# A change to a kernel

A Trainium2 kernel in Tile. Each change is traced through the code before it is run; then its result is given, and at the end why.

## The inputs

The reference program's inputs, by name, type and shape:

~~~text
x: float32 [16, 1024, 256]
adj: float32 [16, 1024, 1024]
L0_gnn_W_w: float32 [256, 256]
L0_gnn_W_b: float32 [256]
L0_gnn_a_w: float32 [512]
L0_gnn_a_b: float32 [1]
L1_gnn_weight: float32 [256, 256]
L1_gnn_bias: float32 [256]
L2_gnn_W_ioux: float32 [512, 256]
L2_gnn_b_ioux: float32 [512]
L2_gnn_W_iouh: float32 [512, 256]
L2_gnn_b_iouh: float32 [512]
L2_gnn_W_coux: float32 [256, 256]
L2_gnn_b_coux: float32 [256]
L2_gnn_W_couh: float32 [256, 256]
L2_gnn_b_couh: float32 [256]
L3_gnn_epsilon: float32 []
L3_gnn_W1: float32 [256, 1024]
L3_gnn_b1: float32 [1024]
L3_gnn_rms_weight: float32 [1024]
L3_gnn_W2: float32 [1024, 256]
L3_gnn_b2: float32 [256]
~~~

## The kernel

This version passes the check below. Parts that the changes do not touch are left out, as marked.

~~~python
from collections import deque
from contextlib import ExitStack
import concourse.bass as bass
import concourse.tile as tile
from concourse import mybir
from concourse.masks import make_identity
from concourse._compat import with_exitstack
F32 = mybir.dt.float32
AF = mybir.ActivationFunctionType
ALU = mybir.AluOpType
AX = mybir.AxisListType
PSUM = bass.MemoryType.PSUM
DRAM = bass.MemoryType.DRAM
P = 128
B, N, D, H = 16, 1024, 256, 1024
NT = N // P
DC = D // P
HC = H // P
S = 16
NS = P // S
G2 = 2
GB = B // G2
GR = GB * S
KS = (1, 1, 2, 2, 2, 2, 2, 5)
BASES = (1, 1, 2, 2, 2, 2, 2, 4)
LN_EPS = 1e-5
RMS_EPS = 1e-6
DEG_EPS = 1e-5
def bcast_row(ap, n):
    return bass.AP(tensor=ap.tensor, offset=ap.offset, ap=[[0, P], [1, n]])
@with_exitstack
def gnn_stack(ctx: ExitStack, tc: tile.TileContext, a: dict, out: bass.AP):
    nc = tc.nc
    const = ctx.enter_context(tc.tile_pool(name="const", bufs=1))
    dram = ctx.enter_context(tc.tile_pool(name="dram", bufs=1, space=DRAM))
    ident = const.tile([P, P], F32, name="ident")
    make_identity(nc, ident)
    ones = const.tile([P, P], F32, name="ones")
    nc.vector.memset(ones, 1.0)
    mhalf = const.tile([P, 1], F32, name="mhalf")
    nc.vector.memset(mhalf, -0.5)
    x2_d = dram.tile([B, N, D], F32, name="x2_d")
    he_d = dram.tile([B, N, D], F32, name="he_d")
    heT_d = dram.tile([B, P, DC, N], F32, name="heT_d")
    hn_d = dram.tile([B, N, D], F32, name="hn_d")
    hs_d = [[dram.tile([GB * P, D], F32, name=f"hs{t}_{g}_d") for g in range(G2)] for t in range(NT)]
    near_d = dram.tile([NT * B * P, P + S], F32, name="near_d")
    next_d = dram.tile([B, NT - 1, P, P - S], F32, name="next_d")
    order_d = dram.tile([2, NT, NS, B, S], mybir.dt.int32, name="order_d")
    step = const.tile([P, P], F32, name="step")
    nc.gpsimd.iota(step, pattern=[[1, P]], base=0, channel_multiplier=0, allow_small_or_imprecise_dtypes=True)
    place = const.tile([P, NT * B], F32, name="place")
    dinv = const.tile([P, B, NT], F32, name="dinv")
    def rows(ap):
        return ap.rearrange("(t p) d -> p t d", p=P)
    def inv_sqrt(pool, src, eps, shape, name, mul=1.0):
        t = pool.tile(shape, F32, name=name + "_v")
        if mul == 1.0:
            nc.vector.tensor_scalar(t, src, eps, None, op0=ALU.add)
        else:
            nc.vector.tensor_scalar(t, src, mul, eps, op0=ALU.mult, op1=ALU.add)
        r = pool.tile(shape, F32, name=name)
        nc.gpsimd.tensor_tensor(r, t, mhalf.to_broadcast(shape), ALU.pow)
        return r
    def ln_relu(small, big, x):
        mv = small.tile([P, NT, 2], F32, name="mv")
        for t in range(NT):
            st = small.tile([P, 6], F32, name="st", bufs=4)
            nc.vector.bn_stats(st, x[:, t])
            nc.vector.bn_aggr(mv[:, t], st)
        rs = inv_sqrt(small, mv[:, :, 1], LN_EPS, [P, NT], "rs")
        h = big.tile([P, NT, D], F32, name="h", bufs=2)
        for t in range(NT):
            nc.vector.tensor_scalar(h[:, t], x[:, t], mv[:, t, 0:1], rs[:, t : t + 1],
                                    op0=ALU.subtract, op1=ALU.mult)
            nc.scalar.activation(h[:, t], h[:, t], AF.Relu)
        return h
    base_d = dram.tile([B, P, DC, P], F32, name="base_d")
    more = [const.tile([1, N // S], mybir.dt.int32, name=f"more{k}") for k in range(2)]
    def orders(pool, psum):
        def piece(j0):
            nz = pool.tile([P, S, P], F32, name="ad")
            for t in range(NT):
                nc.sync.dma_start(nz[t * B : (t + 1) * B], a["adj"][:, t * P + j0 : t * P + j0 + S, t * P : (t + 1) * P])
            nc.vector.tensor_scalar(nz[:, :, j0:], nz[:, :, j0:], 0.0, 2.0, op0=ALU.not_equal, op1=ALU.mult)
            return nz
        def tile_(name, n=P):
            return pool.tile([P, n], F32, name="o_" + name)
        chain = tile_("chain")
        nc.vector.memset(chain, 1.0)
        for j0 in range(0, P, S):
            nz = piece(j0)
            for j in range(j0, min(j0 + S, P - 1)):
                nc.vector.scalar_tensor_tensor(chain[:, j + 1 :], nz[:, j - j0, j + 1 :], chain[:, j : j + 1],
                                               chain[:, j + 1 :], op0=ALU.mult, op1=ALU.max)
            yield
        key = tile_("key")
        nc.vector.tensor_scalar(key, step, 1 / 256, 1.0, op0=ALU.mult, op1=ALU.add)
        nc.vector.tensor_mul(key, key, chain)
        junk = tile_("junk")
        pos = tile_("pos")
        for i in range(P):
            nc.vector.scalar_tensor_tensor(junk, key, key[:, i : i + 1], ones, op0=ALU.is_lt, op1=ALU.mult,
                                           accum_out=pos[:, i : i + 1])
            if i % 32 == 31:
                yield
        pt = psum.tile([P, 512], F32, name="pt")
        nc.tensor.transpose(pt[:, :P], pos, ident)
        nc.vector.tensor_copy(place, pt[:, :P])
        yield
        node = tile_("key")
        for p in range(P):
            nc.vector.scalar_tensor_tensor(junk, pos, float(p), step, op0=ALU.is_equal, op1=ALU.mult,
                                           accum_out=node[:, p : p + 1])
            if p % 32 == 31:
                yield
        first = tile_("first", 2)
        nc.gpsimd.iota(first[:, :1], pattern=[[0, 1]], base=0, channel_multiplier=P, allow_small_or_imprecise_dtypes=True)
        of8 = tile_("of8", GB)
        nc.vector.tensor_reduce(of8, ident.rearrange("p (q r) -> p r q", r=GB), AX.X, ALU.add)
        nc.vector.scalar_tensor_tensor(junk[:, :GB], step[:, :GB], float(P), of8, op0=ALU.mult, op1=ALU.mult,
                                       accum_out=first[:, 1:])
        for k in range(2):
            table = pool.tile([P, P], mybir.dt.int32, name="o_table")
            nc.vector.tensor_scalar(junk, node, first[:, k : k + 1], None, op0=ALU.add)
            nc.vector.tensor_copy(table, junk)
            for t in range(NT):
                nc.sync.dma_start(order_d[k, t].rearrange("s b i -> b s i"),
                                  table[t * B : (t + 1) * B].rearrange("b (s i) -> b s i", i=S))
        yield
        sub = tile_("sub")
        nc.vector.memset(sub, 0.0)
        for s in range(1, NS):
            nc.vector.scalar_tensor_tensor(sub, pos, float(s * S), sub, op0=ALU.is_ge, op1=ALU.add)
        nc.vector.memset(chain, 1.0)
        for j0 in range(0, P, S):
            nz = piece(j0)
            for j in range(j0, min(j0 + S, P - 1)):
                row = nz[:, j - j0, j + 1 :]
                nc.vector.scalar_tensor_tensor(row, sub[:, j + 1 :], sub[:, j : j + 1], row, op0=ALU.is_equal, op1=ALU.mult)
                nc.vector.scalar_tensor_tensor(chain[:, j + 1 :], row, chain[:, j : j + 1], chain[:, j + 1 :],
                                               op0=ALU.mult, op1=ALU.max)
            yield
        top = tile_("top", NS)
        for s in range(NS):
            nc.vector.scalar_tensor_tensor(junk, sub, float(s), chain, op0=ALU.is_equal, op1=ALU.mult)
            nc.vector.tensor_reduce(top[:, s : s + 1], junk, AX.X, ALU.max)
        most = pool.tile([1, NS, NT], F32, name="o_most")
        for s0 in range(0, NS, 4):
            pt = psum.tile([P, 512], F32, name="pt")
            for s in range(4):
                nc.tensor.transpose(pt[:1, s * P : (s + 1) * P], top[:, s0 + s : s0 + s + 1], ident)
            nc.vector.tensor_reduce(most[:, s0 : s0 + 4].rearrange("o s t -> o (s t)"),
                                    pt[:1].rearrange("o (q b) -> o q b", b=B), AX.X, ALU.max)
        need = pool.tile([1, NS, NT], F32, name="o_need")
        nc.vector.memset(need, 1.0)
        for k in range(1, S):
            nc.vector.scalar_tensor_tensor(need, most, 2.0 ** k, need, op0=ALU.is_ge, op1=ALU.add)
        for k in range(2):
            left = pool.tile([1, NT, NS], F32, name="o_left")
            for s in range(NS):
                nc.vector.tensor_scalar(left[:, :, s], need[:, s], float(KS[s] + k), 0.0, op0=ALU.subtract, op1=ALU.max)
            nc.vector.tensor_copy(more[k], left.rearrange("o t s -> o (t s)"))
        yield
    def layers_0_1():
        with ExitStack() as st:
            wp = st.enter_context(tc.tile_pool(name="w01", bufs=1))
            big = st.enter_context(tc.tile_pool(name="big01", bufs=1))
            small = st.enter_context(tc.tile_pool(name="small01", bufs=2))
            psum = st.enter_context(tc.tile_pool(name="psum01", bufs=2, space=PSUM))
            w0 = wp.tile([P, DC, D], F32, name="w0")
            nc.sync.dma_start(w0, a["W_wT"].rearrange("(c p) e -> p c e", p=P))
            w1 = wp.tile([P, DC, D], F32, name="w1")
            nc.sync.dma_start(w1, a["weight"].rearrange("(c p) e -> p c e", p=P))
            vec = {}
            for name, n in (("W_b", D), ("bias", D)):
                vec[name] = wp.tile([P, n], F32, name=name + "_sb")
                nc.sync.dma_start(vec[name], bcast_row(a[name], n))
            we = big.tile([P, DC, D + 1], F32, name="ad")
            nc.sync.dma_start(we[:, :, :D], a["W_w"].rearrange("(c p) d -> p c d", p=P))
            a2 = wp.tile([P, DC], F32, name="a2")
            with nc.allow_non_contiguous_dma(reason="two vectors, once"):
                nc.sync.dma_start(we[:, :, D], a["W_b"].rearrange("(c p) -> p c", p=P))
                nc.sync.dma_start(a2, a["a_w"][D:].rearrange("(c p) -> p c", p=P))
            pv = psum.tile([P, D + 1], F32, name="pmm")
            for c in range(DC):
                nc.tensor.matmul(pv, a2[:, c : c + 1].to_broadcast([P, P]), we[:, c], start=c == 0, stop=c == DC - 1)
            v = wp.tile([P, D + 1], F32, name="v")
            nc.vector.tensor_copy(v, pv)
            gs = [wp.tile([P, NT, 32], F32, name=f"gs{i}") for i in range(2)]
            for g in gs:
                nc.vector.memset(g, 0.0)
                nc.vector.memset(g[:, :, 1:2], 1.0)
            sel = wp.tile([P, 2], F32, name="sel")
            nc.vector.tensor_reduce(sel, ident.rearrange("p (q r) -> p r q", r=32)[:, :2], AX.X, ALU.add)
            def stats(x):
                mv = small.tile([P, NT, 2], F32, name="mv")
                for t in range(NT):
                    s6 = small.tile([P, 6], F32, name="s6", bufs=4)
                    nc.vector.bn_stats(s6, x[:, t])
                    nc.vector.bn_aggr(mv[:, t], s6)
                rs = inv_sqrt(small, mv[:, :, 1], LN_EPS, [P, NT], "rs")
                return mv, rs
            def normed(x, scale, mv, name, bufs):
                shift = small.tile([P, NT], F32, name="shift")
                nc.vector.scalar_tensor_tensor(shift, mv[:, :, 0], -1.0, scale, op0=ALU.mult, op1=ALU.mult)
                h = big.tile([P, NT, D], F32, name=name, bufs=bufs)
                for t in range(NT):
                    nc.scalar.activation(h[:, t], x[:, t], AF.Relu, bias=shift[:, t : t + 1], scale=scale[:, t : t + 1])
                return h
            def sums(at, h, ag):
                def part(n0, c):
                    pa = psum.tile([P, 512], F32, name="pa")
                    for mt in range(NT):
                        nc.tensor.matmul(pa, h[:, mt, c * P : (c + 1) * P], at[n0 // 512][:, mt],
                                         start=mt == 0, stop=mt == NT - 1)
                    if c == 0:
                        nc.scalar.copy(ag[:, c, n0 : n0 + 512], pa)
                    else:
                        nc.vector.tensor_copy(ag[:, c, n0 : n0 + 512], pa)
                return [lambda n0=n0, c=c: part(n0, c) for n0 in (0, 512) for c in range(DC)]
            at, x, q, g, h1, h2, dis = {}, {}, {}, {}, {}, {}, {}
            def load(b):
                x[b] = big.tile([P, NT, D], F32, name="x", bufs=3)
                nc.sync.dma_start(x[b], rows(a["x"][b]))
                at[b] = []
                load_half(b)
            def load_half(b):
                n0 = 512 * len(at[b])
                half = big.tile([P, NT, 512], F32, name="at", bufs=5)
                for t in range(0, NT, 4):
                    nc.sync.dma_start(half[:, t : t + 4], rows(a["adjT"][b])[:, t : t + 4, n0 : n0 + 512])
                at[b].append(half)
            def prepare(b):
                mv, rs = stats(x[b])
                yield
                q[b] = big.tile([P, NT, D], F32, name="q")
                f = small.tile([P, NT], F32, name="f")
                for t in range(NT):
                    nc.vector.tensor_scalar(q[b][:, t], x[b][:, t], mv[:, t, 0:1], 0.0, op0=ALU.subtract, op1=ALU.max)
                    junk = small.tile([P, D], F32, name="junk", bufs=1)
                    nc.vector.scalar_tensor_tensor(junk, q[b][:, t], rs[:, t : t + 1], v[:, :D],
                                                   op0=ALU.mult, op1=ALU.mult, accum_out=f[:, t : t + 1])
                    nc.gpsimd.tensor_tensor(x[b][:, t], x[b][:, t], vec["W_b"], ALU.add)
                g[b] = gs[b % 2]
                nc.scalar.activation(g[b][:, :, 0], f, AF.Exp, bias=v[:, D : D + 1])
                yield
                rg = small.tile([P, NT], F32, name="rg")
                nc.vector.tensor_mul(rg, rs, g[b][:, :, 0])
                for t in range(NT):
                    nc.scalar.activation(q[b][:, t], q[b][:, t], AF.Copy, scale=rg[:, t : t + 1])
                yield
            def layer_0(b, between):
                ds = big.tile([P, N], F32, name="ds")
                for n0 in (0, 512):
                    pd = psum.tile([P, 512], F32, name="pd")
# ... lines 257 to 261 left out
                ag = big.tile([P, DC, N], F32, name="ag", bufs=2)
# ... lines 263 to 266 left out
                pn = psum.tile([P, NT, 2], F32, name="pmm")
                for nt in range(NT):
                    nc.tensor.matmul(pn[:, nt], ds[:, nt * P : (nt + 1) * P], sel, start=True, stop=True)
                rc = small.tile([P, NT], F32, name="rc")
                nc.vector.reciprocal(rc, pn[:, :, 0])
                deg = small.tile([P, NT], F32, name="deg")
                nc.vector.tensor_copy(deg, pn[:, :, 1])
                for nt in range(NT):
                    po = psum.tile([P, D], F32, name="pmm")
                    for c in range(DC):
                        nc.tensor.matmul(po, ag[:, c, nt * P : (nt + 1) * P], w0[:, c], start=c == 0, stop=c == DC - 1)
                    nc.vector.scalar_tensor_tensor(x[b][:, nt], po, rc[:, nt : nt + 1], x[b][:, nt],
                                                   op0=ALU.mult, op1=ALU.add)
                dis[b] = inv_sqrt(small, deg, DEG_EPS, [P, NT], "dis")
                zero = small.tile([P, NT], F32, name="zero")
                nc.vector.tensor_scalar(zero, deg, 0.0, None, op0=ALU.is_equal)
                safe = small.tile([P, NT], F32, name="safe")
                nc.vector.tensor_add(safe, deg, zero)
                nc.vector.reciprocal(safe, safe)
                nc.vector.tensor_scalar(zero, zero, -1.0, 1.0, op0=ALU.mult, op1=ALU.add)
                nc.vector.tensor_mul(dinv[:, b], safe, zero)
            def reshape(b):
                mv, rs = stats(x[b])
                rd = small.tile([P, NT], F32, name="rd")
                nc.vector.tensor_mul(rd, rs, dis[b])
                h1[b] = normed(x[b], rd, mv, "h1", 2)
                for t in range(NT):
                    nc.gpsimd.tensor_tensor(x[b][:, t], x[b][:, t], vec["bias"], ALU.add)
            def layer_1(b, between):
                ag = big.tile([P, DC, N], F32, name="ag", bufs=2)
                for part in sums(at[b], h1[b], ag):
                    part()
                    if between:
                        between.pop(0)()
                for nt in range(NT):
                    po = psum.tile([P, D], F32, name="pmm")
                    for c in range(DC):
                        nc.tensor.matmul(po, ag[:, c, nt * P : (nt + 1) * P], w1[:, c], start=c == 0, stop=c == DC - 1)
                    nc.vector.scalar_tensor_tensor(x[b][:, nt], po, dis[b][:, nt : nt + 1], x[b][:, nt],
                                                   op0=ALU.mult, op1=ALU.add)
                nc.gpsimd.dma_start(rows(x2_d[b]), x[b])
                mv, rs = stats(x[b])
                h2[b] = normed(x[b], rs, mv, "h2", 2)
                nc.gpsimd.dma_start(rows(he_d[b]), h2[b])
            def put_in_order(b):
                ad = big.tile([P, NT, 2 * P], F32, name="ad")
                nc.sync.dma_start(ad[:, 0, P:], a["adjT"][b, :P, :P])
                nc.sync.dma_start(ad[:, 1:], bass.AP(tensor=a["adjT"].tensor, offset=a["adjT"].offset + b * N * N + P * N,
                                                     ap=[[N, P], [P * N + P, NT - 1], [1, 2 * P]]))
                ab = big.tile([P, NT, P], F32, name="ab")
                nc.sync.dma_start(ab, rows(a["adj"][b])[:, :, :P])
                if b not in h2:
                    h2[b] = big.tile([P, NT, D], F32, name="h2", bufs=2)
                    nc.sync.dma_start(h2[b], rows(he_d[b]))
                to = big.tile([P, NT, P], F32, name="to")
                nc.vector.tensor_tensor(to, step[:, None].to_broadcast([P, NT, P]),
                                        place.rearrange("i (t b) -> i t b", b=B)[:, :, b : b + 1].to_broadcast([P, NT, P]),
                                        ALU.is_equal)
                nc.gpsimd.affine_select(out=ad[:, :, P:], in_=ad[:, :, P:], compare_op=ALU.is_gt, fill=0.0, base=0,
                                        pattern=[[0, NT], [-1, P]], channel_multiplier=1)
                nc.gpsimd.affine_select(out=ab[:, 0], in_=ab[:, 0], compare_op=ALU.is_ge, fill=0.0, base=0,
                                        pattern=[[-1, P]], channel_multiplier=1)
                nc.gpsimd.tensor_tensor(ad[:, :, P:], ad[:, :, P:], dinv[:, b][:, :, None].to_broadcast([P, NT, P]), ALU.mult)
                nc.gpsimd.tensor_tensor(ad[:, 1:, :P], ad[:, 1:, :P],
                                        dinv[:, b, 1:][:, :, None].to_broadcast([P, NT - 1, P]), ALU.mult)
                yield
                hT = big.tile([P, DC, N], F32, name="hT")
                for c in range(DC):
                    for t0 in range(0, NT, 4):
                        pt = psum.tile([P, 512], F32, name="pt")
                        for t in range(4):
                            nc.tensor.matmul(pt[:, t * P : (t + 1) * P], h2[b][:, t0 + t, c * P : (c + 1) * P], to[:, t0 + t],
                                             start=True, stop=True)
                        if c == 0:
                            nc.scalar.copy(hT[:, c, t0 * P : (t0 + 4) * P], pt)
                        else:
                            nc.vector.tensor_copy(hT[:, c, t0 * P : (t0 + 4) * P], pt)
                    if c == DC - 1:
                        nc.gpsimd.dma_start(heT_d[b], hT)
                    yield
                ao = big.tile([P, NT, 2 * P], F32, name="hT")
                nc.gpsimd.memset(ao[:, NT - 1, P : P + S], 0.0)
                for t0 in range(0, NT, 2):
                    pt = psum.tile([P, 2, 2, P], F32, name="pt")
                    for t in (t0, t0 + 1):
                        nc.tensor.matmul(pt[:, t - t0, 0], ad[:, t, P:], to[:, t], start=True, stop=True)
                        if t + 1 < NT:
                            nc.tensor.matmul(pt[:, t - t0, 1], ad[:, t + 1, :P], to[:, t + 1], start=True, stop=True)
                    n = 4 * P if t0 + 2 < NT else 3 * P
                    got = ao[:, t0 : t0 + 2].rearrange("p t n -> p (t n)")[:, :n]
                    pt = pt.rearrange("p t k n -> p (t k n)")[:, :n]
                    if t0 % 4 == 0:
                        nc.scalar.copy(got, pt)
                    else:
                        nc.vector.tensor_copy(got, pt)
                        yield
                nc.gpsimd.dma_start(near_d.rearrange("(t b j) n -> b j t n", t=NT, b=B)[b], ao[:, :, : P + S])
                nc.gpsimd.dma_start(next_d[b].rearrange("t j n -> j t n"), ao[:, : NT - 1, P + S :])
                pb = psum.tile([P, 512], F32, name="pt")
                for j in range(NT):
                    nc.tensor.matmul(pb[:, :D], ab[:, j], h2[b][:, j], start=j == 0, stop=j == NT - 1)
                bs = small.tile([P, D], F32, name="bo", bufs=1)
                nc.scalar.activation(bs, pb[:, :D], AF.Copy, scale=dinv[:, b, 0:1])
                yield
                pt = psum.tile([P, 512], F32, name="pt")
                for c in range(DC):
                    nc.tensor.matmul(pt[:, c * P : (c + 1) * P], bs[:, c * P : (c + 1) * P], to[:, 0], start=True, stop=True)
                bo = small.tile([P, DC, P], F32, name="bo", bufs=1)
                nc.vector.tensor_copy(bo, pt[:, :D].rearrange("p (c i) -> p c i", c=DC))
                nc.gpsimd.dma_start(base_d[b], bo)
                del h2[b]
                yield
            when = {4: (0, 1), 5: (2, 3)}
            when.update({b + 2: (b,) for b in range(4, B)})
            parts_of_orders = orders(big, psum)
            load(0)
            load_half(0)
            for _ in prepare(0):
                pass
            for i in range(B + 2):
                if i + 1 < B:
                    load(i + 1)
                jobs = []
                for b in when.get(i, ()):
                    if b < i - 2:
                        del h2[b]
                    job = put_in_order(b)
                    next(job)
                    jobs += [lambda job=job: next(job)] * 6
                per = -(-len(jobs) // 4)
                slots = [jobs[k * per : (k + 1) * per] for k in range(4)]
                def slot():
                    for part in slots.pop(0):
                        part()
                    next(parts_of_orders, None)
                if i < B:
                    layer_0(i, [slot] * 4)
                while slots:
                    slot()
                between = []
                if i < B:
                    between.append(lambda: reshape(i))
                if i + 1 < B:
                    rows_of = prepare(i + 1)
                    between += [lambda: next(rows_of)] * 3
                    second = between[1]
                    between[1] = lambda: (load_half(i + 1), second())
                if 1 <= i <= B:
                    layer_1(i - 1, between)
                for part in between:
                    part()
    def layer_2():
        with ExitStack() as st:
            wp = st.enter_context(tc.tile_pool(name="w2", bufs=1))
            psum = st.enter_context(tc.tile_pool(name="psum2", bufs=1, space=PSUM))
            wh = wp.tile([P, DC, 3 * D], F32, name="wh")
            wx = wp.tile([P, DC, 3 * D], F32, name="wx")
            def load_w(t, io, co):
                nc.sync.dma_start(t[:, :, : 2 * D], a[io].rearrange("(c p) e -> p c e", p=P))
                nc.sync.dma_start(t[:, :, 2 * D :], a[co].rearrange("(c p) e -> p c e", p=P))
            load_w(wx, "W_iouxT", "W_couxT")
            br = wp.tile([P, DC], F32, name="br")
            br2 = wp.tile([P, DC], F32, name="br2")
            with nc.allow_non_contiguous_dma(reason="biases, once"):
                nc.sync.dma_start(br, a["b_ioux"][:D].rearrange("(c p) -> p c", p=P))
                nc.sync.dma_start(br2, a["b_iouh"][:D].rearrange("(c p) -> p c", p=P))
            nc.vector.tensor_add(br, br, br2)
            bzc = wp.tile([P, 2 * D], F32, name="bzc")
            bzc2 = wp.tile([P, 2 * D], F32, name="bzc2")
            for t, io, co in ((bzc, "b_ioux", "b_coux"), (bzc2, "b_iouh", "b_couh")):
                nc.sync.dma_start(t[:, :D], bcast_row(a[io][D:], D))
                nc.sync.dma_start(t[:, D:], bcast_row(a[co], D))
            nc.vector.tensor_add(bzc, bzc, bzc2)
            own = wp.tile([P, GB], F32, name="own")
            nc.vector.tensor_reduce(own, ident.rearrange("p (b j) -> p b j", b=GB), AX.X, ALU.add)
            before = wp.tile([P, GB, S], F32, name="before")
            nc.gpsimd.affine_select(out=before.rearrange("p b i -> p (b i)"), in_=ones, compare_op=ALU.is_gt, fill=0.0,
                                    base=0, pattern=[[1, P]], channel_multiplier=-1)
            nc.vector.tensor_mul(before, before, own[:, :, None].to_broadcast([P, GB, S]))
            big = st.enter_context(tc.tile_pool(name="big2", bufs=2))
            work = st.enter_context(tc.tile_pool(name="work2", bufs=2))
            def base_tasks(t, bxt):
                jts = [j for j in range(NT) if j != t - 1]
                loaded, state = {}, {}
                def load(b):
                    ab = big.tile([P, NT, P], F32, name="ab")
                    nc.sync.dma_start(ab, rows(a["adj"][b])[:, :, t * P : (t + 1) * P])
                    hb = big.tile([P, NT, D], F32, name="hb")
                    if t > 2:
                        nc.sync.dma_start(hb[:, : t - 2], rows(hn_d[b])[:, : t - 2])
                    if t > 1:
                        nc.sync.dma_start(hb[:, t - 2], hs_d[t - 2][b // GB][b % GB * P : (b % GB + 1) * P])
                    nc.sync.dma_start(hb[:, t:], rows(he_d[b])[:, t:])
                    loaded[b] = ab, hb
                def mask(b):
                    ab, _ = loaded[b]
                    nc.gpsimd.affine_select(out=ab[:, t], in_=ab[:, t], compare_op=ALU.is_ge, fill=0.0, base=0,
                                            pattern=[[-1, P]], channel_multiplier=1)
                def summed(b, pb):
                    if b not in state:
                        to = big.tile([P, P], F32, name="to")
                        nc.vector.tensor_scalar(to, step, place[:, t * B + b : t * B + b + 1], None, op0=ALU.is_equal)
                        state[b] = [to]
                        bs = big.tile([P, D], F32, name="bs")
                        nc.scalar.activation(bs, pb, AF.Copy, scale=dinv[:, b, t : t + 1])
                        state[b].append(bs)
                def task(b, k, held):
                    def run():
                        if k == 0:
                            if b == 0:
                                mask(0)
                            if b + 1 < B:
                                load(b + 1)
                            held.append(psum.tile([P, D], F32, name="pf", bufs=3))
                        pb = held[0]
                        ab, hb = loaded[b]
                        nc.tensor.matmul(pb, ab[:, jts[k]], hb[:, jts[k]], start=k == 0, stop=k == len(jts) - 1)
                        if k == len(jts) - 3 and b + 1 < B:
                            mask(b + 1)
                        if k == len(jts) - 1:
                            del loaded[b]
                            return lambda: summed(b, pb)
                    return 0.43, run
                def turn(b, held):
                    def run():
                        summed(b, held[0])
                        to, bs = state.pop(b)
                        pt = psum.tile([P, DC, P], F32, name="pf", bufs=3)
                        for c in range(DC):
                            nc.tensor.matmul(pt[:, c], bs[:, c * P : (c + 1) * P], to, start=True, stop=True)
                        return lambda: nc.vector.tensor_copy(bxt[:, :, b], pt)
                    return 0.44, run
                load(0)
                tasks = deque()
                for b in range(B):
                    held = []
                    tasks.append([task(b, k, held) for k in range(len(jts))])
                    if b:
                        tasks[-1].insert(2, last)
                    last = turn(b, held)
                tasks[-1].append(last)
                return tasks
            def last_tasks(t, bxt):
                n = P - S
                loaded = {}
                def load(b0):
                    ao = big.tile([P, 2, n], F32, name="ao")
                    nc.sync.dma_start(ao, next_d[b0 : b0 + 2, t - 1].rearrange("b p i -> p b i"))
                    hr = big.tile([P, 2, D], F32, name="hr")
                    nc.sync.dma_start(hr, hs_d[t - 1][b0 // GB][b0 % GB * P : (b0 % GB + 2) * P]
                                      .rearrange("(b p) d -> p b d", p=P))
                    loaded[b0] = ao, hr
                def task(b):
                    def run():
                        b0 = b - b % 2
                        ao, hr = loaded[b0]
                        if b % 2 == 0 and b + 2 < B:
                            load(b + 2)
                        pl = psum.tile([P, DC, n], F32, name="pf", bufs=3)
                        for c in range(DC):
                            nc.tensor.matmul(pl[:, c], hr[:, b - b0, c * P : (c + 1) * P], ao[:, b - b0],
                                             start=True, stop=True)
                        to = bxt[:, :, b, S:]
                        return lambda: nc.vector.tensor_add(to, to, pl)
# ... lines 531 to 533 left out
            def load_he(t):
                he = big.tile([P, DC, B, P], F32, name="he")
                for c in range(DC):
                    nc.sync.dma_start(he[:, c], heT_d[:, :, c, t * P : (t + 1) * P].rearrange("b p i -> p b i"))
                return he
            table = [wp.tile([P, G2, NT, NS], mybir.dt.int32, name=f"table{k}") for k in range(2)]
# ... lines 540 to 544 left out
            def row(k, g, t, s):
                return bass.IndirectOffsetOnAxis(ap=table[k][:, g, t, s : s + 1], axis=0)
            class Sub:
                def __init__(self, t, s):
                    self.s = s
                    self.n = P - s * S + (S if t + 1 < NT else 0)
                    self.aj = big.tile([P, G2, P + S], F32, name="aj")
                    for g in range(G2):
                        nc.gpsimd.indirect_dma_start(out=self.aj[:, g], out_offset=None, in_=near_d[:, :],
                                                     in_offset=row(0, g, t, s))
                def own(self):
                    j0 = self.s * S
                    self.ai = big.tile([P, G2, GB * S], F32, name="ai")
                    for g in range(G2):
                        nc.gpsimd.tensor_tensor(self.ai[:, g].rearrange("p (b i) -> p b i", b=GB),
                                                self.aj[:, g, j0 : j0 + S][:, None].to_broadcast([P, GB, S]), before, ALU.mult)
                def behind(self):
                    n, j0 = self.n - S, (self.s + 1) * S
                    self.bd = None
                    if n > 0:
                        self.bd = big.tile([P, G2, GB, P], F32, name="bd")
                        for g in range(G2):
                            nc.gpsimd.tensor_tensor(
                                self.bd[:, g, :, :n], self.aj[:, g, j0 : j0 + n][:, None].to_broadcast([P, GB, n]),
                                own[:, :, None].to_broadcast([P, GB, n]), ALU.mult)
            class Gates:
                def __init__(self, he, s):
                    self.hs = big.tile([P, DC, G2 * GR], F32, name="hs")
                    for c in range(DC):
                        nc.gpsimd.tensor_copy(self.hs[:, c].rearrange("p (b i) -> p b i", b=B),
                                              he[:, c, :, s * S : (s + 1) * S])
                    self.gr = big.tile([P, DC, G2 * GR], F32, name="gr")
                    self.gz = big.tile([P, G2, 2 * D], F32, name="gz")
                    self.tasks = [lambda k=k: self.z(k) for k in range(G2)] + [lambda k=k: self.r(k) for k in range(DC)]
                def r(self, e):
                    pg = psum.tile([P, 2 * D], F32, name="pf", bufs=3)
                    for c in range(DC):
                        nc.tensor.matmul(pg[:, : G2 * GR], wx[:, c, e * P : (e + 1) * P], self.hs[:, c],
                                         start=c == 0, stop=c == DC - 1)
                    return lambda: nc.scalar.activation(self.gr[:, e], pg[:, : G2 * GR], AF.Identity,
                                                        bias=br[:, e : e + 1])
                def z(self, g):
                    pg = psum.tile([P, 2 * D], F32, name="pf", bufs=3)
                    for c in range(DC):
                        nc.tensor.matmul(pg, self.hs[:, c, g * GR : (g + 1) * GR], wx[:, c, D:],
                                         start=c == 0, stop=c == DC - 1)
                    return lambda: nc.vector.tensor_add(self.gz[:, g], pg, bzc)
                def seed_r(self):
                    nc.scalar.activation(pr, self.gr, AF.Copy)
                def seed_zc(self):
                    nc.scalar.activation(pc, self.gz[:, :, D:], AF.Copy)
                    nc.vector.tensor_copy(pz, self.gz[:, :, :D])
            def next_block(h, bd, n, start):
                for c in range(DC):
                    for g in range(G2):
                        nc.tensor.matmul(pnx[:, c, g * GR : (g + 1) * GR], h[:, g, c * P : (c + 1) * P],
                                         bd[:, g, :, n : n + S], start=start and c == 0 and g == 0, stop=True,
                                         skip_group_check=True)
            def far_tasks(bxt, h, sub):
                bd, s = sub.bd, sub.s
                far = P - (s + 2) * S
                def task(g, c, b4):
                    def run():
                        pf = psum.tile([P, 4, far], F32, name="pf", bufs=3)
                        nc.tensor.matmul(pf, h[:, g, c * P : (c + 1) * P], bd[:, g, b4 : b4 + 4, S : S + far],
                                         start=True, stop=True)
                        to = bxt[:, c, g * GB + b4 : g * GB + b4 + 4, P - far :]
                        return lambda: nc.vector.tensor_add(to, to, pf)
                    return 0.0067 * far, run
# ... lines 614 to 619 left out
            pr = psum.tile([P, DC, G2 * GR], F32, name="pr")
            pz = psum.tile([P, G2, D], F32, name="pz")
            pc = psum.tile([P, G2, D], F32, name="pc")
            pnx = psum.tile([P, DC, G2 * GR], F32, name="pnx")
            def add(to, lhsT, rhs):
                nc.tensor.matmul(to, lhsT, rhs, start=False, stop=True, skip_group_check=True)
            late = []
            def evict():
                while late:
                    late.pop(0)()
            def change(dh, x, ai, fill):
                px = psum.tile([P, DC, G2 * GR], F32, name="pa")
# ... lines 632 to 636 left out
                dx = work.tile([P, DC, G2 * GR], F32, name="dx", bufs=1)
# ... lines 638 to 642 left out
            def round_(dx, x, rx, h, fill, to):
                for e in range(DC):
                    for c in range(DC):
                        add(pr[:, e], wh[:, c, e * P : (e + 1) * P], dx[:, c])
                xr = psum.tile([P, G2, D], F32, name="pa")
                for g in range(G2):
                    for c in range(DC):
                        nc.tensor.transpose(xr[:, g, c * P : (c + 1) * P], x[:, c, g * GR : (g + 1) * GR], ident)
                for g in range(G2):
                    for c in range(DC):
                        add(pz[:, g], dx[:, c, g * GR : (g + 1) * GR], wh[:, c, D : 2 * D])
                evict()
                r = work.tile([P, DC, G2 * GR], F32, name="r")
                drx = r
                if rx is not None:
                    drx = work.tile([P, DC, G2 * GR], F32, name="drx", bufs=1)
# ... lines 659 to 663 left out
                z = work.tile([P, G2, D], F32, name="z")
                nc.scalar.activation(z, pz, AF.Sigmoid)
                w = work.tile([P, G2, D], F32, name="w")
                nc.scalar.activation(w, pz, AF.Sigmoid, scale=-1.0)
                for g in range(G2):
                    for c in range(DC):
                        add(pc[:, g], drx[:, c, g * GR : (g + 1) * GR], wh[:, c, 2 * D :])
                nc.vector.tensor_mul(z, z, xr)
                if h is not None:
                    nc.vector.tensor_sub(z, z, h)
                fill()
                hc = work.tile([P, G2, D], F32, name="hc", bufs=1)
# ... lines 676 to 681 left out
            def one_more(x, rx, h, ho, ai, tasks=()):
                tasks = list(tasks)
                def fill():
                    if tasks:
                        late.append(tasks.pop(0)())
                fill()
                dh = work.tile([P, G2, D], F32, name="dh", bufs=1)
# ... lines 689 to 697 left out
            with tc.manual_schedule(engines={mybir.EngineType.PE, mybir.EngineType.DVE, mybir.EngineType.Activation, mybir.EngineType.Pool}):
# ... lines 699 to 701 left out
                bxt = big.tile([P, DC, B, P], F32, name="bxt")
# ... lines 703 to 714 left out
                for t in range(NT):
                    base_todo = deque()
                    if t + 1 < NT:
                        bxt_next = big.tile([P, DC, B, P], F32, name="bxt")
                        base_todo = base_tasks(t + 1, bxt_next)
                    n_more = [nc.values_load_multi_w_load_instructions(
                        more[k][0:1, t * NS : (t + 1) * NS], min_val=0, max_val=S,
                        skip_runtime_bounds_check_because="a chain has at most S links")[1] for k in range(2)]
                    for s in range(NS):
                        ahead = (t, s + 1) if s + 1 < NS else (t + 1, 0)
                        K = KS[s]
# ... lines 726 to 731 left out
                        else:
# ... lines 733 to 740 left out
                            while any(lists):
                                i = max(range(2), key=lambda i: len(lists[i]) / max(sizes[i], 1))
                                todo.append(lists[i].pop(0))
                        total = sum(cost for cost, _ in todo)
                        spent = part = 0.0
                        def fill(weight):
                            nonlocal spent, part
                            part += weight
                            while todo and (part > 0.999 or spent + 0.5 * todo[0][0] < part * total):
                                cost, task = todo.pop(0)
                                spent += cost
                                late.append(task() or (lambda: None))
                        unit = 1 / (1.5 + 2.1 * K - 0.8)
                        x = work.tile([P, DC, G2 * GR], F32, name="x")
# ... lines 755 to 766 left out
                        h = work.tile([P, G2, D], F32, name="h")
                        ho = work.tile([P, G2, D], F32, name="ho")
# ... lines 769 to 777 left out
                        for k in range(1, K):
                            dx = change(dh, x, sub.ai, lambda: fill(0.8 * unit))
                            if k < K - 1:
                                dh = work.tile([P, G2, D], F32, name="dh", bufs=1)
                                rx = round_(dx, x, rx, ho, lambda: fill(1.3 * unit), dh)
                                nc.gpsimd.tensor_tensor(ho, ho, dh, ALU.add)
                            else:
                                rx = round_(dx, x, rx, None, lambda: fill(1.0), h)
# ... lines 786 to 804 left out
                        if s + 1 < NS:
                            near = psum.tile([P, DC, G2 * GR], F32, name="pa")
# ... lines 807 to 817 left out
    def layer_3():
        with ExitStack() as st:
            wp = st.enter_context(tc.tile_pool(name="w3", bufs=1))
            big = st.enter_context(tc.tile_pool(name="big3", bufs=2))
            small = st.enter_context(tc.tile_pool(name="small3", bufs=2))
            psum = st.enter_context(tc.tile_pool(name="psum3", bufs=2, space=PSUM))
            w1 = wp.tile([P, DC, H], F32, name="w1")
            nc.sync.dma_start(w1, a["W1"].rearrange("(c p) e -> p c e", p=P))
            w2 = wp.tile([P, HC, D], F32, name="w2")
            nc.sync.dma_start(w2, a["W2"].rearrange("(c p) e -> p c e", p=P))
            b1 = wp.tile([P, HC], F32, name="b1")
            rw = wp.tile([P, HC], F32, name="rw")
# ... lines 830 to 832 left out
            b2 = wp.tile([P, D], F32, name="b2")
            nc.sync.dma_start(b2, bcast_row(a["b2"], D))
            eps = wp.tile([P, 1], F32, name="eps")
            nc.sync.dma_start(eps, bcast_row(a["epsilon"], 1))
            eye = wp.tile([P, P], F32, name="eye")
            nc.vector.tensor_scalar(eye, ident, eps, None, op0=ALU.mult)
            NH = 512
            at, x, hn, h = {}, {}, {}, {}
            def load(b):
                x[b] = big.tile([P, NT, D], F32, name="x", bufs=3)
                hn[b] = big.tile([P, NT, D], F32, name="hn", bufs=1)
                nc.sync.dma_start(x[b], rows(x2_d[b]))
                nc.sync.dma_start(hn[b][:, : NT - 1], rows(hn_d[b])[:, : NT - 1])
                nc.sync.dma_start(hn[b][:, NT - 1], hs_d[NT - 1][b // GB][b % GB * P : (b % GB + 1) * P])
                at[b] = big.tile([P, NT, N], F32, name="at")
                for t in range(0, NT, 2):
                    nc.sync.dma_start(at[b][:, t : t + 2], rows(a["adjT"][b])[:, t : t + 2])
            def prepare(b):
                for t in range(NT):
                    nc.gpsimd.tensor_tensor(at[b][:, t, t * P : (t + 1) * P], at[b][:, t, t * P : (t + 1) * P], eye, ALU.add)
                nc.vector.tensor_add(x[b], x[b], hn[b])
                h[b] = ln_relu(small, big, x[b])
                for t in range(NT):
                    nc.gpsimd.tensor_tensor(x[b][:, t], x[b][:, t], b2, ALU.add)
            def sums(b):
                ag = big.tile([P, DC, N], F32, name="ag")
                def part(n0, c):
                    pa = psum.tile([P, NH], F32, name="pa")
                    for mt in range(NT):
                        nc.tensor.matmul(pa, h[b][:, mt, c * P : (c + 1) * P], at[b][:, mt, n0 : n0 + NH],
                                         start=mt == 0, stop=mt == NT - 1)
                    if c == 0:
                        nc.scalar.copy(ag[:, c, n0 : n0 + NH], pa)
                    else:
                        nc.vector.tensor_copy(ag[:, c, n0 : n0 + NH], pa)
                return ag, [lambda n0=n0, c=c: part(n0, c) for n0 in range(0, N, NH) for c in range(DC)]
            def inner(ag, n0, between):
                hh = big.tile([P, HC, NH], F32, name="hh")
                ss = small.tile([P, NH], F32, name="ss")
                for k in range(HC):
                    ph = psum.tile([P, NH], F32, name="ph")
# ... lines 874 to 876 left out
                    sq = ss if k == 0 else small.tile([P, NH], F32, name="sq")
                    nc.scalar.activation(sq, ph, AF.Square, bias=b1[:, k : k + 1])
                    nc.vector.tensor_scalar(hh[:, k], ph, b1[:, k : k + 1], None, op0=ALU.add)
                    if k:
                        nc.gpsimd.tensor_tensor(ss, ss, sq, ALU.add)
                    if k in between:
                        between[k]()
                return hh, ss
            def norm(hh, ss):
                got = {}
                def mean():
                    pq = psum.tile([P, NH // P], F32, name="pq", bufs=1)
                    for n in range(NH // P):
                        nc.tensor.matmul(pq[:, n : n + 1], ss[:, n * P : (n + 1) * P], ones[:, 0:1], start=True, stop=True)
                    got["rms"] = inv_sqrt(small, pq, RMS_EPS, [P, NH // P], "rms", mul=1.0 / H)
                def spread():
                    pr = psum.tile([P, NH], F32, name="pr", bufs=1)
                    for n in range(NH // P):
                        nc.tensor.transpose(pr[:, n * P : (n + 1) * P], got["rms"][:, n : n + 1].to_broadcast([P, P]), ident)
                    got["pr"] = pr
                def apply(quarter):
                    for k in (2 * quarter, 2 * quarter + 1):
                        nc.vector.tensor_mul(hh[:, k], hh[:, k], got["pr"])
                        nc.scalar.activation(hh[:, k], hh[:, k], AF.Silu, scale=rw[:, k : k + 1])
                return mean, spread, apply
            def outer(b, hh, n0, apply=None):
                for k in range(NH // P):
                    t = n0 // P + k
                    po = psum.tile([P, D], F32, name="po")
                    for c in range(HC):
                        nc.tensor.matmul(po, hh[:, c, k * P : (k + 1) * P], w2[:, c], start=c == 0, stop=c == HC - 1)
                    if apply:
                        apply(k)
                    nc.vector.tensor_add(x[b][:, t], x[b][:, t], po)
# ... lines 911 to 943 left out
def kernel(**inputs):
# ... lines 945 to 976 left out
    for name, v in given.items():
        v = np.ascontiguousarray(v)
        arrays["in_" + name] = v
        aps[name] = nc.dram_tensor("in_" + name, v.shape, mybir.dt.from_np(v.dtype), kind="ExternalInput").ap()
    out = nc.dram_tensor("out_0", (B, N, D), F32, kind="ExternalOutput").ap()
# ... lines 982 to 986 left out
~~~

## The check

Each version is built for the chip and then run in the instruction-level simulator with its race detector on. The run must end, and the outputs must be finite and agree with the reference within bounds. A version can fail by a data race, a semaphore race, a deadlock, NaN or inf, wrong values, a read of memory that it has not written, or a refusal by the build. The simulator fills memory that was never written with NaN and refuses most reads of bytes that still belong to an earlier tile. Tile gives a tile its slot at its first write; tiles of one tag take their slots in the order in which the code first writes them, while other ready work may be reordered; a deadlock over slots is found when the kernel is built. The race detector takes semaphore waits and drains, with what follows from them, as order. Queue order serves between TensorE's matmuls and transposes, except in the row-tile case below; on another engine it does not order a compute instruction's write after an earlier compute instruction's read, whatever the distance. It also counts as data races, when nothing orders them, two engines on one PSUM bank and 32-partition quadrant, reads included; two matmuls from different row tiles of one tiling mode into one bank and quadrant; and two Pool instructions in which different Q7 cores both read or both write the same 16 partitions, the cores being counted from each operand's start partition. A wait on an engine's compute instruction covers its earlier compute instructions. Most reads of SBUF or PSUM bytes last written under another tensor's name are refused, padding included.

## Change 1, to the kernel above

~~~diff
--- before.py
+++ after.py
@@ -21,7 +21,7 @@
 G2 = 2
 GB = B // G2
 GR = GB * S
-KS = (1, 1, 2, 2, 2, 2, 2, 5)
+KS = (1, 1, 1, 1, 1, 2, 2, 4)
 BASES = (1, 1, 2, 2, 2, 2, 2, 4)
 LN_EPS = 1e-5
 RMS_EPS = 1e-6
@@ -78,25 +78,37 @@
     base_d = dram.tile([B, P, DC, P], F32, name="base_d")
     more = [const.tile([1, N // S], mybir.dt.int32, name=f"more{k}") for k in range(2)]
     def orders(pool, psum):
-        def piece(j0):
+        def piece(j0, op, value):
             nz = pool.tile([P, S, P], F32, name="ad")
             for t in range(NT):
                 nc.sync.dma_start(nz[t * B : (t + 1) * B], a["adj"][:, t * P + j0 : t * P + j0 + S, t * P : (t + 1) * P])
-            nc.vector.tensor_scalar(nz[:, :, j0:], nz[:, :, j0:], 0.0, 2.0, op0=ALU.not_equal, op1=ALU.mult)
+            nc.vector.tensor_scalar(nz[:, :, j0:], nz[:, :, j0:], 0.0, value, op0=op, op1=ALU.mult)
             return nz
         def tile_(name, n=P):
             return pool.tile([P, n], F32, name="o_" + name)
-        chain = tile_("chain")
-        nc.vector.memset(chain, 1.0)
+        TOP = 1000.0
+        bins = tile_("bins")
+        nc.vector.memset(bins, TOP)
+        open_, below, held, fit = tile_("open", S), tile_("below", S), tile_("held", S), tile_("fit", S + 1)
+        nc.vector.tensor_scalar(open_, step[:, :S], -1.0, TOP - 1, op0=ALU.mult, op1=ALU.add)
+        nc.vector.tensor_scalar(below, open_, 1.0, None, op0=ALU.add)
+        nc.vector.memset(held, 0.0)
         for j0 in range(0, P, S):
-            nz = piece(j0)
-            for j in range(j0, min(j0 + S, P - 1)):
-                nc.vector.scalar_tensor_tensor(chain[:, j + 1 :], nz[:, j - j0, j + 1 :], chain[:, j : j + 1],
-                                               chain[:, j + 1 :], op0=ALU.mult, op1=ALU.max)
-            yield
+            nz = piece(j0, ALU.is_equal, 2 * TOP)
+            for j in range(j0, j0 + S):
+                mine = bins[:, j : j + 1]
+                nc.vector.scalar_tensor_tensor(fit[:, :S], below, mine, open_, op0=ALU.is_le, op1=ALU.mult)
+                nc.vector.tensor_scalar(fit[:, S:], mine, 1.0, TOP - 1 - S, op0=ALU.subtract, op1=ALU.min)
+                nc.vector.tensor_reduce(mine, fit, AX.X, ALU.max)
+                nc.vector.scalar_tensor_tensor(held, open_, mine, held, op0=ALU.is_equal, op1=ALU.add)
+                nc.vector.scalar_tensor_tensor(open_, held, float(S), open_, op0=ALU.is_lt, op1=ALU.mult)
+                if j + 1 < P:
+                    nc.vector.scalar_tensor_tensor(bins[:, j + 1 :], nz[:, j - j0, j + 1 :], mine, bins[:, j + 1 :],
+                                                   op0=ALU.add, op1=ALU.min)
+                if j % 8 == 7:
+                    yield
         key = tile_("key")
-        nc.vector.tensor_scalar(key, step, 1 / 256, 1.0, op0=ALU.mult, op1=ALU.add)
-        nc.vector.tensor_mul(key, key, chain)
+        nc.vector.scalar_tensor_tensor(key, bins, -256.0, step, op0=ALU.mult, op1=ALU.add)
         junk = tile_("junk")
         pos = tile_("pos")
         for i in range(P):
@@ -132,9 +144,10 @@
         nc.vector.memset(sub, 0.0)
         for s in range(1, NS):
             nc.vector.scalar_tensor_tensor(sub, pos, float(s * S), sub, op0=ALU.is_ge, op1=ALU.add)
+        chain = tile_("bins")
         nc.vector.memset(chain, 1.0)
         for j0 in range(0, P, S):
-            nz = piece(j0)
+            nz = piece(j0, ALU.not_equal, 2.0)
             for j in range(j0, min(j0 + S, P - 1)):
                 row = nz[:, j - j0, j + 1 :]
                 nc.vector.scalar_tensor_tensor(row, sub[:, j + 1 :], sub[:, j : j + 1], row, op0=ALU.is_equal, op1=ALU.mult)
@@ -376,8 +389,8 @@
                 nc.gpsimd.dma_start(base_d[b], bo)
                 del h2[b]
                 yield
-            when = {4: (0, 1), 5: (2, 3)}
-            when.update({b + 2: (b,) for b in range(4, B)})
+            when = {5: (0, 1), 6: (2, 3), 7: (4, 5)}
+            when.update({b + 2: (b,) for b in range(6, B)})
             parts_of_orders = orders(big, psum)
             load(0)
             load_half(0)
~~~

### Trace

**Step 1. The diff, in order.**
- `KS` goes to `(1, 1, 1, 1, 1, 2, 2, 4)`. It sets `K` per sub-block and the subtraction that fills `more`.
- `piece(j0, op, value)` has its compare and factor passed in; the tag stays `ad` in `big01` (bufs=1).
- The first chain pass becomes a bin packing over `bins`, `open_`, `below`, `held`, `fit` (tags `o_bins`, `o_open`, `o_below`, `o_held`, `o_fit`), with a yield at each `j % 8 == 7`.
- `key` is built from `bins` and `step`.
- The second pass takes `chain = tile_("bins")` and passes `not_equal, 2.0`.
- `when` moves the first `put_in_order` from `i = 4` to `i = 5`, two batches at each of 5, 6 and 7.

**Step 2. `KS`.** `left` is `max(need - (KS[s] + k), 0)`, so a lower `KS` raises `more`, still non-negative and at most 15, inside `max_val=S`. With `K = 1`, `for k in range(1, K)` is empty; `s = 0, 1` already take that path. `BASES` still sums to 16. The uses of `n_more` and the `one_more` calls are partly left out, so nothing further is claimed there.

**Step 3. Bin values by hand.** `open_ = 999 - step` gives 999, 998, ..., 984, and `below` gives 1000, ..., 985.
- At `j = 0`, `mine = 1000`. Every `below` is <= 1000, so `fit[:, :16] = open_`. `fit[:, 16] = min(999, 983) = 983`. The maximum is 999, and `held[0] = 1`.
- A later node with an edge gets `min(1000, 0 + 999) = 999`; without an edge, `min(1000, 2000 + 999) = 1000`.
- A node with limit 999 sees `1000 <= 999` false and takes 998.

Does a successor always lie strictly lower? `below <= mine` means open < limit, and the fallback is at most `mine - 1`. Yes. After sixteen nodes `held < 16` is false, so `open_` becomes 0 and cannot win against 983 or a lower positive fallback. At `j = 127` the guard `if j + 1 < P` skips the empty slice.

**Step 4. Keys.** `-256 * bins + step` has magnitude at most 256000, exact in fp32 below 2^24, and `step` < 256 breaks ties uniquely. A lower bin gives a larger key, so a successor sorts later. `pos` is therefore a permutation.

**Step 5. Operands and first writes.** `fit` is 17 wide: columns 0..15 are written by the product and column 16 by the `tensor_scalar`, both before the reduce. `held` gets a memset, `bins` a memset, `below` comes from `open_`. `nz[:, :, j0:]` is compared and read from `j + 1 > j0`. All are SBUF fp32 tiles starting at partition 0, so the quadrant hazard named by the Trainium skill's "VectorE: DVE Perf Modes" has no place here. The chained DVE read-after-writes need waits, which the framework emits from the tile accesses.

**Step 6. Tag reuse of `o_bins`.** The last reader of the first tile is the `key` instruction. `chain` is first written much later in the same generator, and its memset covers all 128 columns. Closed.

**Step 7. Space in layers 0/1, bytes per partition.**
- `big01` without orders: x 24576, at 81920, q 8192, ad 8192, ds 4096, ag 16384, h1 16384, h2 16384, ab 4096, to 4096, hT 8192: 192512.
- Orders before: six of 512, three of 32, three of 256: 3936.
- `w01`: 4096 + 2048 + 32 + 1056 + 2048 + 32 = 9312.
- `small01`: mv 128, s6 128, twelve small tags 768, junk 1024, bo 1024: 3072.
- `const`: 2560 + 32 + 512 = 3104.

The old sum is 211936. The new tags add 64 * 3 + 96 = 288, giving 212224 against 208 KiB = 212992. It fits, with the skill's size being approximate.

**Step 8. The new yields inside a piece.** A piece now stays live over a yield. Could `put_in_order` ask for the single `ad` slot in that gap? The first pass has 8 pieces * 2 yields = 16 calls, at 4 per `i`, so it ends with `i = 3`. `put_in_order` starts at `i = 5`. The second pass consumes each piece before its yield. No overlap.

**Step 9. Who writes `place` before `put_in_order` reads it?** The writer is `nc.vector.tensor_copy(place, pt[:, :P])` in `orders`. The first reader is `nc.vector.tensor_tensor(to, ..., place.rearrange(...)[:, :, b : b + 1]..., ALU.is_equal)`, which stands before the first `yield` of `put_in_order`.

Generator calls in the new code:
- calls 1 to 16: bins, stopping after j = 7, 15, ..., 127;
- call 17: `key`, then `pos` for i = 0..31; calls 18, 19 and 20 end at i = 63, 95 and 127;
- call 21: the transpose and the copy into `place`.

Calls made by the main loop: `slots` has exactly four entries even when `jobs` is empty (`per = 0`, four empty lists). Each `slot()` does `slots.pop(0)` and one `next(parts_of_orders, None)`, and `while slots: slot()` finishes any left. Part of `layer_0` is left out, but it cannot change the count: a fifth `slot()` would pop an empty list and fewer are made up. So `i = 0..4` gives 5 * 4 = 20 calls. No call precedes the loop, as `orders(big, psum)` only creates the generator.

**Step 10. The start of `i = 5`.** `when[5]` is `(0, 1)`. Before any slot runs, the code does `job = put_in_order(b)` and `next(job)`. That executes the `to` comparison on `place` with only 20 calls made. Call 21 comes with the first slot of `i = 5`, after both reads. Both batches 0 and 1 read `place` ahead of its only writer in the traced program.

Check with the old code: the first pass took 8 calls, `pos` 4, and `place` came in call 13, the first slot of `i = 3`; the first reader was at `i = 4`. That had margin. The new count misses by one call.

Could scheduling repair it? A read traced before a write gets a write-after-read relation, not a dependency on the later value. Nothing else writes `place`, which comes from `const` with no memset. The read meets a tile without a first write.

**Step 11. Remaining places.** At `i = 6` and `7`, `place` exists. The range `b + 2` from 6 starts at `i = 8`, and `if b < i - 2: del h2[b]` followed by the reload from `he_d` covers batches 0, 2 and 4. `orders` needs 16 + 4 + 1 + 4 + 1 + 8 + 1 = 35 calls of 72 available, so `order_d` and `more` are complete before layer 2.

**Step 12. Weighing.** The packing, the keys, the operands and the space hold. The fault is the use of `place` one generator call before its copy, fixed by the trace order and so present on every schedule. Unwritten NaN in `is_equal` would also give bad selection matrices for batches 0 and 1, but the read itself comes first. The forecast is a read of memory that was never written.

Verdict before the run: it reads memory that it has not written, or goes out of bounds (chance of passing: 4 in 100).

### Result

The version read memory that it had not written, or went out of bounds.

~~~text
RuntimeError: Attempt to read data for sbuf tensor place_94 (id: 10) accessed memory that's uninitialized
~~~

## Trying a fix

Steps 9 and 10 found this fault. The message's place_94 is `place`: its copy falls in generator call 21, while the 20 calls of `i = 0..4` precede the reads of batches 0 and 1. The repair must bring that copy to call 20 or earlier; wider `pos` portions do so and leave the packing and `when` alone.

~~~diff
--- before.py
+++ after.py
@@ -115,5 +115,5 @@
             nc.vector.scalar_tensor_tensor(junk, key, key[:, i : i + 1], ones, op0=ALU.is_lt, op1=ALU.mult,
                                            accum_out=pos[:, i : i + 1])
-            if i % 32 == 31:
+            if i % 64 == 63:
                 yield
         pt = psum.tile([P, 512], F32, name="pt")
~~~

The bins still take calls 1 to 16. `pos` now takes 17 and 18, and the copy into `place` is call 19, the third slot of `i = 4`, ahead of both reads at `i = 5`. The second pass takes calls 25 to 32 and `more` is filled in call 33 of 72. Tiles and space are unchanged. The remaining risk is a fault that the first one hid, in the left-out lines that use the lower `KS`. Chance of passing: 85 in 100.

The patched version passed the check.

The run confirms that the copy now precedes both reads and that the lower `KS` passes; the patched version was not run on a chip. The patch cures the fault and gives up two of the four `pos` yields, so two slots carry 64 comparisons each. "must bring that copy to call 20 or earlier" is false: a later start in `when` would also put the copy ahead of the reads (not run).

## Why change 1 failed

Dependencies follow the order in which the code traces the accesses: outside a dynamic loop's body, a write traced after a read cannot feed that read, whatever order the scheduler then picks. `next(job)` traces the comparison into `to` before any slot of the same `i`. That the refused read is batch 0's is likely.

The kernel before the change was protected by its count: the copy came in call 13, at `i = 3`, ahead of the first reader at `i = 4`.

A chip would compare `step` with whatever bytes SBUF held there, so the selection matrices for batches 0 and 1 could be wrong (not run).

The trace in hindsight. Steps 9 and 10 decided it, and their count of 21 against 20 holds.

Step 11 is false in "covers batches 0, 2 and 4": `b < i - 2` holds for 0 and 1 at `i = 5`, 2 and 3 at `i = 6`, and 4 at `i = 7`, so batches 0 to 4 are reloaded. The verdict does not depend on it. Its total of 35 calls recounts; the patched version takes 33.

Step 9 noted that part of `layer_0` is left out, and bounded it by `slots` and `while slots`. Step 7's space sum recounts to 212224; the failing run got as far as a read, so the build accepted the space. Step 2 left the uses of `n_more` open; the patched version passes with the lower `KS`, so the check found no fault there.

To carry over. When a change adds yields to a generator that other work advances, changes how often it is advanced, or moves the point where its result is used, count the calls up to the yield that follows the write and compare them with the calls made before the first reader is traced, including readers that run before the first slot of that iteration.
